# Attention kernel: transpose schedule, evacuation split between two engines, chunk-0 normalisation, start-up order and weight-piece placement

A Trainium2 kernel in raw Bass, reviewed for correctness before it was run.

## The reference

~~~python
import numpy as np
import jax
import jax.numpy as jnp
def _softmax(x, axis=-1):
    return jax.nn.softmax(x, axis=axis)
def _gelu(x):
    return jax.nn.gelu(x, approximate=True)
def _silu(x):
    return jax.nn.silu(x)
def _sigmoid(x):
    return jax.nn.sigmoid(x)
def _layernorm(x, axis=-1, eps=1e-05):
    m = jnp.mean(x, axis=axis, keepdims=True)
    v = jnp.var(x, axis=axis, keepdims=True)
    return (x - m) / jnp.sqrt(v + eps)
def _scatter_add(tgt, idx, src, axis=0):
    return tgt.at[idx].add(src)
def _segment_sum(src, seg, n):
    return jax.ops.segment_sum(src, seg, n)
kernel_name = 'mk_prb_d1_jaxref_r8_813696'
def setup_inputs(seed: int=0):
    np.random.seed(seed)
    _w = jnp.asarray
    def _L0_attn_setup():
        import jax, jax.numpy as jnp
        import numpy as np
        import math
        N_EMBED = 256
        N_HEAD = 16
        KV_PER_HEAD = 4
        N_GROUPS = N_HEAD // KV_PER_HEAD
        HEAD_DIM = N_EMBED // N_HEAD
        EPS = 1e-06
        ROPE_BASE = 10000.0
        def rope_tables(seq_len, dim):
            inv_freq = 1.0 / ROPE_BASE ** (jnp.arange(0, dim, 2, dtype=jnp.float32) / dim)
            pos = jnp.arange(seq_len, dtype=jnp.float32)
            freqs = pos[:, None] * inv_freq[None, :]
            return (jnp.cos(freqs), jnp.sin(freqs))
        def apply_rope(x, cos, sin):
            x1 = x[..., ::2]
            x2 = x[..., 1::2]
            c = cos[None, None, :, :]
            s = sin[None, None, :, :]
            r1 = x1 * c - x2 * s
            r2 = x1 * s + x2 * c
            return jnp.stack([r1, r2], axis=-1).reshape(x.shape)
        key = jax.random.key(seed)
        ks = jax.random.split(key, 10)
        B, T, C = (2, 256, N_EMBED)
        kv_dim = N_GROUPS * HEAD_DIM
        std = 0.02
        x = jax.random.normal(ks[0], (B, T, C), dtype=jnp.float32)
        Wq = jax.random.normal(ks[1], (C, C), dtype=jnp.float32) * std
        bq = jnp.zeros((C,), dtype=jnp.float32)
        Wk = jax.random.normal(ks[2], (C, kv_dim), dtype=jnp.float32) * std
        bk = jnp.zeros((kv_dim,), dtype=jnp.float32)
        Wv = jax.random.normal(ks[3], (C, kv_dim), dtype=jnp.float32) * std
        bv = jnp.zeros((kv_dim,), dtype=jnp.float32)
        Wo = jax.random.normal(ks[4], (C, C), dtype=jnp.float32) * std
        bo = jnp.zeros((C,), dtype=jnp.float32)
        alpha = jnp.ones((N_HEAD,), dtype=jnp.float32)
        return {'x': x, 'Wq': Wq, 'bq': bq, 'Wk': Wk, 'bk': bk, 'Wv': Wv, 'bv': bv, 'Wo': Wo, 'bo': bo, 'alpha': alpha}
    _L0_attn_in = _L0_attn_setup()
    def _L0_ffn_setup():
        import jax, jax.numpy as jnp
        import numpy as np
        GROUP_SIZE = 64
        def ternary_quant(w_fp32, g=GROUP_SIZE):
            w = w_fp32.astype(jnp.bfloat16)
            w_g = w.reshape(-1, g)
            scale = jnp.clip(jnp.mean(jnp.abs(w_g), axis=-1, keepdims=True), 1e-08, None)
            q = jnp.clip(jnp.round(w_g / scale), -1, 1)
            w_hat = (q * scale).reshape(w.shape)
            return w + jax.lax.stop_gradient(w_hat - w)
        def rms_norm(x):
            eps = jnp.finfo(x.dtype).eps.astype(jnp.float32)
            xf = x.astype(jnp.float32)
            inv = jax.lax.rsqrt(jnp.mean(xf * xf, axis=-1, keepdims=True) + eps)
            return (xf * inv).astype(x.dtype)
        key = jax.random.key(seed)
        k1, k2, k3 = jax.random.split(key, 3)
        B, S, D = (2, 256, 256)
        H = 4 * D
        x = jax.random.normal(k1, (B, S, D), dtype=jnp.float32).astype(jnp.bfloat16)
        w_gate_up = jax.random.normal(k2, (2 * H, D), dtype=jnp.float32) * 0.02
        w_proj = jax.random.normal(k3, (D, H), dtype=jnp.float32) * 0.02
        return {'x': x, 'w_gate_up': w_gate_up, 'w_proj': w_proj}
    _L0_ffn_in = _L0_ffn_setup()
    _d = {'L0_attn_x': _L0_attn_in['x'], 'L0_attn_Wq': _L0_attn_in['Wq'], 'L0_attn_bq': _L0_attn_in['bq'], 'L0_attn_Wk': _L0_attn_in['Wk'], 'L0_attn_bk': _L0_attn_in['bk'], 'L0_attn_Wv': _L0_attn_in['Wv'], 'L0_attn_bv': _L0_attn_in['bv'], 'L0_attn_Wo': _L0_attn_in['Wo'], 'L0_attn_bo': _L0_attn_in['bo'], 'L0_attn_alpha': _L0_attn_in['alpha'], 'L0_ffn_w_gate_up': _L0_ffn_in['w_gate_up'], 'L0_ffn_w_proj': _L0_ffn_in['w_proj']}
    _x0 = _d['L0_attn_x']
    _d['L0_attn_x'] = jax.random.normal(jax.random.fold_in(jax.random.key(seed), 1), (1, 2048, 256), dtype=_x0.dtype)
    del _x0
    return _d
def reference(L0_attn_x, L0_attn_Wq, L0_attn_bq, L0_attn_Wk, L0_attn_bk, L0_attn_Wv, L0_attn_bv, L0_attn_Wo, L0_attn_bo, L0_attn_alpha, L0_ffn_w_gate_up, L0_ffn_w_proj):
    def _L0_attn_ref(x, Wq, bq, Wk, bk, Wv, bv, Wo, bo, alpha):
        import jax, jax.numpy as jnp
        import numpy as np
        import math
        N_EMBED = 256
        N_HEAD = 16
        KV_PER_HEAD = 4
        N_GROUPS = N_HEAD // KV_PER_HEAD
        HEAD_DIM = N_EMBED // N_HEAD
        EPS = 1e-06
        ROPE_BASE = 10000.0
        def rope_tables(seq_len, dim):
            inv_freq = 1.0 / ROPE_BASE ** (jnp.arange(0, dim, 2, dtype=jnp.float32) / dim)
            pos = jnp.arange(seq_len, dtype=jnp.float32)
            freqs = pos[:, None] * inv_freq[None, :]
            return (jnp.cos(freqs), jnp.sin(freqs))
        def apply_rope(x, cos, sin):
            x1 = x[..., ::2]
            x2 = x[..., 1::2]
            c = cos[None, None, :, :]
            s = sin[None, None, :, :]
            r1 = x1 * c - x2 * s
            r2 = x1 * s + x2 * c
            return jnp.stack([r1, r2], axis=-1).reshape(x.shape)
        B, T, C = x.shape
        hd = HEAD_DIM
        q = (x @ Wq + bq).reshape(B, T, N_HEAD, hd).transpose(0, 2, 1, 3)
        k = (x @ Wk + bk).reshape(B, T, N_GROUPS, hd).transpose(0, 2, 1, 3)
        v = (x @ Wv + bv).reshape(B, T, N_GROUPS, hd).transpose(0, 2, 1, 3)
        k = jnp.repeat(k, KV_PER_HEAD, axis=1)
        v = jnp.repeat(v, KV_PER_HEAD, axis=1)
        q_hat = q / (jnp.linalg.norm(q, axis=-1, keepdims=True) + EPS)
        k_hat = k / (jnp.linalg.norm(k, axis=-1, keepdims=True) + EPS)
        factor = (alpha * math.sqrt(hd)).reshape(1, N_HEAD, 1, 1)
        q_scaled = q_hat * factor
        cos, sin = rope_tables(T, hd)
        q_r = apply_rope(q_scaled, cos, sin)
        k_r = apply_rope(k_hat, cos, sin)
        scores = jnp.einsum('bhtd,bhsd->bhts', q_r, k_r) / math.sqrt(hd)
        causal = jnp.tril(jnp.ones((T, T), dtype=bool))
        scores = jnp.where(causal[None, None], scores, -jnp.inf)
        attn = jax.nn.softmax(scores, axis=-1)
        y = jnp.einsum('bhts,bhsd->bhtd', attn, v)
        y = y.transpose(0, 2, 1, 3).reshape(B, T, C)
        return y @ Wo + bo
    def _L0_ffn_ref(x, w_gate_up, w_proj):
        import jax, jax.numpy as jnp
        import numpy as np
        GROUP_SIZE = 64
        def ternary_quant(w_fp32, g=GROUP_SIZE):
            w = w_fp32.astype(jnp.bfloat16)
            w_g = w.reshape(-1, g)
            scale = jnp.clip(jnp.mean(jnp.abs(w_g), axis=-1, keepdims=True), 1e-08, None)
            q = jnp.clip(jnp.round(w_g / scale), -1, 1)
            w_hat = (q * scale).reshape(w.shape)
            return w + jax.lax.stop_gradient(w_hat - w)
        def rms_norm(x):
            eps = jnp.finfo(x.dtype).eps.astype(jnp.float32)
            xf = x.astype(jnp.float32)
            inv = jax.lax.rsqrt(jnp.mean(xf * xf, axis=-1, keepdims=True) + eps)
            return (xf * inv).astype(x.dtype)
        wq_gu = ternary_quant(w_gate_up)
        gu = jnp.einsum('bsd,hd->bsh', x, wq_gu)
        gate, up = jnp.split(gu, 2, axis=-1)
        h = jax.nn.silu(gate) * up
        hn = rms_norm(h)
        wq_p = ternary_quant(w_proj)
        return jnp.einsum('bsh,dh->bsd', hn, wq_p)
    x = L0_attn_x
    xn = _layernorm(x, axis=-1)
    x = x + _L0_attn_ref(xn, L0_attn_Wq, L0_attn_bq, L0_attn_Wk, L0_attn_bk, L0_attn_Wv, L0_attn_bv, L0_attn_Wo, L0_attn_bo, L0_attn_alpha) + _L0_ffn_ref(xn, L0_ffn_w_gate_up, L0_ffn_w_proj)
    return x
_drawn_inputs = setup_inputs
def setup_inputs(seed=0):
    import zlib
    import numpy as np
    out = dict(_drawn_inputs(seed))
    spreads = {'L0_attn_bq': (0.0, 0.8),
     'L0_attn_bk': (0.0, 0.8),
     'L0_attn_bv': (0.0, 0.298),
     'L0_attn_bo': (0.0, 0.1),
     'L0_attn_alpha': (1.0, 0.6)}
    factors = {'L0_attn_Wq': 8.0, 'L0_attn_Wk': 8.0, 'L0_attn_Wv': 8.0}
    for name, (base, spread) in spreads.items():
        noise = np.random.default_rng([zlib.crc32(name.encode()), seed]).standard_normal(out[name].shape)
        drawn = base * np.exp(spread * noise) if base else spread * noise
        out[name] = jnp.asarray(drawn.astype(out[name].dtype))
    for name, factor in factors.items():
        out[name] = (out[name] * factor).astype(out[name].dtype)
    return out
~~~

## The kernel before

This version passed the check below.

Parts that the change does not touch are left out, as marked.

~~~python
import concourse.bass as bass
from concourse import mybir
from contextlib import ExitStack
import numpy as np
T, C = 2048, 256
HEADS, GROUPS, D = 16, 4, 16
RATIO = HEADS // GROUPS
F = 4 * C
BLK = 128
NBLK = T // BLK
CH = 512
NCH = T // CH
BPC = CH // BLK
KV = GROUPS * D
QK = C + KV
QKV = C + 2 * KV
QKH = HEADS + GROUPS
PARTS = 6
SPLIT = PARTS * D
ROWS = SPLIT + 3
HSTR = 100
LAG = 2
PRING = 3
GW = 64
WPIECE = 512
WCOLS = (2 * F // 128) * C + (C // 128) * F
NPIECE = WCOLS // WPIECE
GU_PIECES = (2 * F // 128) * C // WPIECE
PIECE_PASS = [(2, 0), (2, 1), (2, 2)] + [(3, 0)] * 2 + [(3, 1)] * 2 + [(3, 2)] * 2 + [(3, 3)] * 3
BOUND_OK = 40.0
TURN_AHEAD = [[1], []] + [[2, 3]] + [[p + 1] for p in range(3, NBLK // 2 - 1)] + [[]]
def attention_plan():
    steps = [(c, i, sb) for c in range(NCH) for i in range(RATIO) for sb in range(BPC * (c + 1))]
    plan = [("T", 0, k) for k in range(5)] + [("R", 0)]
    first = {}
    for n, (c, i, sb) in enumerate(steps):
        first.setdefault(c, n)
    for n, (c, i, sb) in enumerate(steps):
        if n == first[c] and c > 0:
            plan.append(("R", c))
        plan.append(("S", n))
        if n >= LAG:
            plan.append(("V", n - LAG))
        if c + 1 < NCH:
            left = first[c + 1] - 1 - n
            if left < 5:
                plan.append(("T", c + 1, 4 - left))
        if c > 0 and n == first[c] + 15:
            plan.append(("O", c - 1))
        if c == NCH - 1 and n in (first[c] + 56, first[c] + 58, first[c] + 60):
            plan.append(("W", (n - first[c] - 56) // 2))
    for n in range(len(steps) - LAG, len(steps)):
        plan.append(("V", n))
    return steps, plan
def layer_kernel(nc, x_d, wq_d, bq_d, wk_d, bk_d, wv_d, bv_d, wo_d, bo_d, alpha_d, wgu_d, wp_d,
                 cos_d, sin_d, out_d):
    f32, bf16, f16, i32 = mybir.dt.float32, mybir.dt.bfloat16, mybir.dt.float16, mybir.dt.int32
    ALU, ACT, AX = mybir.AluOpType, mybir.ActivationFunctionType, mybir.AxisListType
    steps, plan = attention_plan()
    NSTEP = len(steps)
    x_v = x_d.rearrange("a (n p) c -> p (a n) c", p=BLK)
    out_v = out_d.rearrange("a (n p) c -> p (a n) c", p=BLK)
    cos_v = cos_d.rearrange("(n p) d -> p n d", p=BLK)
    sin_v = sin_d.rearrange("(n p) d -> p n d", p=BLK)
    wgu_v = wgu_d.rearrange("(r p) c -> p r c", p=128)
    wp_v = wp_d.rearrange("(r p) c -> p r c", p=128)
    ctx = ExitStack()
    with ctx:
        def sb(name, shape, dt):
            return ctx.enter_context(nc.sbuf_tensor(name, shape, dt))
        def sem(name):
            return ctx.enter_context(nc.semaphore(name))
# ... lines 73 to 92 left out
        xT = stacks[:, HEADS * CH:2 * HEADS * CH].bitcast(f32).rearrange("p (a t) -> p a t", a=2)
        probs = sb("probs", [128, PRING * GROUPS * CH], f32)
        probs_v = probs[:, :].rearrange("p (r g t) -> p r g t", r=PRING, g=GROUPS)
        xn = probs[:, 0:NBLK * C].rearrange("p (n c) -> p n c", c=C)
        yraw = sb("yraw", [128, 2, CH], f32)
        ynum = sb("ynum", [128, 2, CH], f32)
        yden = sb("yden", [128, 2, CH], f32)
        ra = sb("ra", [128, BPC * QK], f32)
        rb = sb("rb", [128, BPC * QK], f32)
        w32 = sb("w32", [128, WPIECE], f32)
        wb = sb("wb", [128, WPIECE], bf16)
        wpos = sb("wpos", [128, WPIECE], bf16)
        wneg = sb("wneg", [128, WPIECE], bf16)
        wq = sb("wq", [128, WCOLS], bf16)
        identf = sb("identf", [128, 128], f32)
        identb = sb("identb", [128, 128], bf16)
        upneg = sb("upneg", [128, 128], f32)
        ones = sb("ones", [128, 1], f32)
        stats = sb("stats", [128, NBLK, 6], f32)
        mv = sb("mv", [128, NBLK, 2], f32)
        nmr = sb("nmr", [128, NBLK], f32)
        n2 = sb("n2", [128, BPC * QKH], f32)
        nva = sb("nva", [128, BPC * QKH], f32)
        nvb = sb("nvb", [128, BPC * QKH], f32)
        nvy = sb("nvy", [128, BPC * QKH], f32)
        rstd = sb("rstd", [128, NBLK], f32)
        gsum = sb("gsum", [128, WPIECE // GW], f32)
        gsc = sb("gsc", [128, WPIECE // GW], bf16)
        gthr = sb("gthr", [128, WPIECE // GW], f32)
        gthn = sb("gthn", [128, WPIECE // GW], f32)
        ash = sb("ash", [128, HEADS], f32)
        amax = sb("amax", [128, 1], f32)
        bigf = sb("bigf", [128, 1], i32)
        NHT = F // 128
        HR = 6
        SS_BANK = 1
        DLAG = 4
        hparts = stacks[:, 0:HR * 3 * CH].rearrange("p (r k t) -> p r k t", r=HR, k=3)
        fr = probs[:, :].rearrange("p (n t) -> p n t", t=CH)
        silu, hbuf, res, sq, ssum = fr[:, 0:2, :], fr[:, 2:5, :], fr[:, 5:8, :], fr[:, 8:10, :], fr[:, 10:12, :]
        pp = ctx.enter_context(nc.psum_tensor("pp", [128, 8, 512], f32))
        def pair(slot):
            return pp[:, 2 * slot:2 * slot + 2, :]
        def pair16(slot):
            return pair(slot).rearrange("p b t -> p (b t)").bitcast(bf16)
        def acc(i):
            return pp[:, 6 + i % 2, :]
        x_in = [sem(f"x_in{c}") for c in range(NCH)]
        wqkv_in, small_in, wo_in, w_in = sem("wqkv_in"), sem("small_in"), sem("wo_in"), sem("w_in")
        const_ready = sem("const_ready")
        pool_step = sem("pool_step")
        dve_step = sem("dve_step")
        rstd_ready = sem("rstd_ready")
        xn_ready = sem("xn_ready")
        xT_psum = sem("xT_psum")
        xT_ready = sem("xT_ready")
        xh_ready = sem("xh_ready")
        xl_ready = sem("xl_ready")
        qkv_psum = sem("qkv_psum")
        qkv_ready = sem("qkv_ready")
        v_ready = sem("v_ready")
        qk_biased = sem("qk_biased")
        stack_ready = sem("stack_ready")
        turned = sem("turned")
        turned_out = sem("turned_out")
        scores_ready = sem("scores_ready")
        probs_ready = sem("probs_ready")
        masked = sem("masked")
        values_done = sem("values_done")
        acc_out = sem("acc_out")
        y_in = [sem("y_in0"), sem("y_in1")]
        y_ready = sem("y_ready")
        o_psum, o_out = sem("o_psum"), sem("o_out")
        xbo_ready = sem("xbo_ready")
        w_cast = sem("w_cast")
        w_quant = sem("w_quant")
        w_turned, w_turned_out = sem("w_turned"), sem("w_turned_out")
        rm_scores, rm_done = sem("rm_scores"), sem("rm_done")
        rm_turned, rm_turned_out = sem("rm_turned"), sem("rm_turned_out")
        rm_step, rm_written = sem("rm_step"), sem("rm_written")
        big_ready = sem("big_ready")
        gate_psum, up_psum = sem("gate_psum"), sem("up_psum")
        silu_ready, h_ready, h1_ready, res_ready, h2_ready, h3_ready = (
            sem(n) for n in ("silu_ready", "h_ready", "h1_ready", "res_ready", "h2_ready", "h3_ready"))
        sq_ready, ssum_ready, ss_psum = sem("sq_ready"), sem("ssum_ready"), sem("ss_psum")
        ss_out = sem("ss_out")
        down_done = sem("down_done")
        final_ready = sem("final_ready")
        out_done = sem("out_done")
        block = ctx.enter_context(nc.Block())
        ring = []
        users = []
        s_no = t_no = o_no = w_no = 0
        for e in plan:
            if e[0] == "S":
                for p in range(2):
                    users.append((("S", e[1], p), (probs_ready, 2 * e[1] + p + 1)))
            elif e[0] == "T":
                t_no += 1
                users.append((e, (turned_out, t_no)))
            elif e[0] == "O":
                o_no += 1
                users.append((e, (o_out, o_no)))
            elif e[0] == "W":
                w_no += 1
                users.append((e, (w_turned_out, w_no)))
        SLOT = {u: k % 3 for k, (u, _) in enumerate(users)}
        FREED = {u: (users[k - 3][1] if k >= 3 else None) for k, (u, _) in enumerate(users)}
        MASKED = {}
        for n, (c, i, s) in enumerate(steps):
            if s >= BPC * c:
                MASKED[n] = len(MASKED) * 2 + 2
        LASTV = {}
        for n, (c, i, s) in enumerate(steps):
            LASTV[(c, i)] = n
        NT = 5
        PIECES = {(c, i): [] for c in range(NCH) for i in range(RATIO)}
        for k in range(NPIECE):
            PIECES[PIECE_PASS[k]].append(k)
        def offset(n):
            c, _, s = steps[n]
            return max(0, (s - BPC * c) * BLK)
        @block.sync
        def _(sp):
            for c in range(NCH):
                sp.dma_start(x[:, BPC * c:BPC * (c + 1), :], x_v[:, BPC * c:BPC * (c + 1), :]).then_inc(x_in[c], 16)
            for u in range(2):
                for t in range(2):
                    i = 2 * t + u
                    sp.dma_start(wo[64 * u:64 * u + 64, t, :],
                                 wo_d.rearrange("(g i d) n -> i g d n", i=RATIO, d=D)[i]).then_inc(wo_in, 16)
            def load_weights(k):
                if k < GU_PIECES:
                    src = wgu_v[:, 2 * k:2 * k + 2, :]
                    dst = w32[:, :].rearrange("p (r c) -> p r c", c=C)
                else:
                    j = k - GU_PIECES
                    src = wp_v[:, j // 2, (j % 2) * WPIECE:(j % 2 + 1) * WPIECE]
                    dst = w32[:, :]
                sp.dma_start(dst, src).then_inc(w_in, 16)
            load_weights(0)
            for c in range(NCH):
                for i in range(RATIO):
# ... lines 236 to 239 left out
                    sp.wait_ge(acc_out, RATIO * c + i + 1)
                    if i == 0 and c:
                        sp.wait_ge(o_psum, c)
                    half = slice(64 * (i % 2), 64 * (i % 2) + 64)
# ... lines 244 to 247 left out
                sp.dma_start(out_v[:, BPC * c:BPC * (c + 1), :], x[:, BPC * c:BPC * (c + 1), :]).then_inc(out_done, 16)
            sp.wait_ge(out_done, 16 * NCH)
        @block.gpsimd
        def _(pool):
            steps_done = [0]
            def link(ins):
                steps_done[0] += 1
                ins.then_inc(pool_step, 1)
                pool.wait_ge(pool_step, steps_done[0])
            link(nc.gpsimd.memset(identf[:], 0.0))
            link(nc.gpsimd.affine_select(out=identf[:], in_=identf[:], compare_op=ALU.not_equal, fill=1.0, base=0,
                                         pattern=[[-1, 128]], channel_multiplier=1))
            nc.gpsimd.tensor_copy(identb[:], identf[:])
            link(nc.gpsimd.memset(upneg[:], 0.0))
            nc.gpsimd.affine_select(out=upneg[:], in_=upneg[:], compare_op=ALU.is_ge, fill=-3e38, base=0,
                                    pattern=[[-1, 128]], channel_multiplier=1)
            nc.gpsimd.memset(ones[:], 1.0)
            nc.gpsimd.memset(qs[:, :, HEADS:QKH, SPLIT:ROWS], 1.0)
            nc.gpsimd.memset(vst[:, :, :, 1:2 * D:2], 1.0).then_inc(const_ready, 1)
            for c in range(NCH):
                pool.wait_ge(rstd_ready, 1 if c == 0 else 2)
                for b in range(BPC * c, BPC * (c + 1)):
                    nc.gpsimd.tensor_scalar(xn[:, b, :], x[:, b, :], rstd[:, b:b + 1], nmr[:, b:b + 1],
                                            ALU.mult, ALU.add).then_inc(xn_ready, 1)
            pool.wait_ge(small_in, 16 * 7)
            for c in range(NCH):
                pool.wait_ge(qkv_ready, BPC * (c + 1))
                nc.gpsimd.tensor_tensor(
                    vst[:, BPC * c:BPC * (c + 1), :, 0:2 * D:2],
                    qkv_v[:, BPC * c:BPC * (c + 1), QK:QKV].rearrange("p n (g d) -> p n g d", g=GROUPS),
                    bqkv[:, None, QK:QKV].broadcast_to([128, BPC, KV]).rearrange("p n (g d) -> p n g d", g=GROUPS),
                    ALU.add).then_inc(v_ready, 1)
            for c in range(1, NCH):
                rows = qkv_v[:, BPC * c:BPC * (c + 1), 0:QK]
                nc.gpsimd.tensor_tensor(rows, rows, bqkv[:, None, 0:QK].broadcast_to([128, BPC, QK]),
                                        ALU.add).then_inc(qk_biased, 1)
            for c in range(NCH):
                cols = slice(CH * c, CH * (c + 1))
                pool.wait_ge(xh_ready, CH // (2 * BLK) * (c + 1))
                nc.gpsimd.tensor_tensor(xl[:, :, cols], xT[:, :, cols], xh[:, :, cols], ALU.subtract).then_inc(xl_ready, 1)
            for n, (c, i, s) in enumerate(steps):
                if n in MASKED:
                    off = offset(n)
                    for p in range(2):
                        pool.wait_ge(probs_ready, 2 * n + p + 1)
                        v = probs_v[:, n % PRING, 2 * p:2 * p + 2, off:off + BLK]
                        nc.gpsimd.affine_select(out=v, in_=v, compare_op=ALU.is_ge, fill=0.0, base=0,
                                                pattern=[[0, 2], [1, BLK]], channel_multiplier=-1).then_inc(masked, 1)
                if s == BPC * c + BPC - 1 and i == 0:
                    nc.gpsimd.tensor_tensor(x[:, BPC * c:BPC * (c + 1), :], x[:, BPC * c:BPC * (c + 1), :],
                                            bo[:, None, :].broadcast_to([128, BPC, C]), ALU.add).then_inc(xbo_ready, 1)
            for n in range(NCH * NHT):
                c, ht = divmod(n, NHT)
                pool.wait_ge(sq_ready, n + 1)
                if ht == 0:
                    if c >= 2:
                        pool.wait_ge(ss_psum, c - 1)
                    nc.gpsimd.tensor_copy(ssum[:, c % 2, :], sq[:, n % 2, :]).then_inc(ssum_ready, 1)
                else:
                    pool.wait_ge(ssum_ready, n)
                    nc.gpsimd.tensor_tensor(ssum[:, c % 2, :], ssum[:, c % 2, :], sq[:, n % 2, :],
                                            ALU.add).then_inc(ssum_ready, 1)
        @block.scalar
        def _(act):
            act.dma_start(wqkv[:, :, 0:C], wq_d.rearrange("(a p) n -> p a n", p=128)).then_inc(wqkv_in, 16)
            act.dma_start(wqkv[:, :, C:QK], wk_d.rearrange("(a p) n -> p a n", p=128)).then_inc(wqkv_in, 16)
            act.dma_start(wqkv[:, :, QK:QKV], wv_d.rearrange("(a p) n -> p a n", p=128)).then_inc(wqkv_in, 16)
            for dst, src, w in ((bqkv[:, 0:C], bq_d, C), (bqkv[:, C:QK], bk_d, KV), (bqkv[:, QK:QKV], bv_d, KV),
                                (bo[:, :], bo_d, C), (alpha[:, :], alpha_d, HEADS)):
                act.dma_start(dst, src[None, :].broadcast_to([128, w])).then_inc(small_in, 16)
            act.dma_start(cost[:, :, :], cos_v).then_inc(small_in, 16)
            act.dma_start(sint[:, :, :], sin_v).then_inc(small_in, 16)
            def x_turned(pb):
                act.wait_ge(xT_psum, pb + 1)
                src = pp[:, pb % 2, :].rearrange("p (a t) -> p a t", a=2)
                cols = slice(2 * BLK * pb, 2 * BLK * (pb + 1))
                nc.scalar.copy(xT[:, :, cols], src).then_inc(xT_ready, 1)
                nc.scalar.copy(xh[:, :, cols], src).then_inc(xh_ready, 1)
            x_turned(0)
            for pb in range(NBLK // 2):
                for p in TURN_AHEAD[pb]:
                    x_turned(p)
                for b in (2 * pb, 2 * pb + 1):
                    act.wait_ge(qkv_psum, b + 1)
                    nc.scalar.copy(qkv_v[:, b, :], pp[:, 2 + b % 4, 0:QKV]).then_inc(qkv_ready, 1)
            for n in range(NSTEP):
                off = offset(n)
                if n >= PRING:
                    act.wait_ge(values_done, n - PRING + 1)
                for p in range(2):
                    act.wait_ge(scores_ready, 2 * n + p + 1)
                    nc.scalar.activation(probs_v[:, n % PRING, 2 * p:2 * p + 2, off:CH],
                                         pair(SLOT[("S", n, p)])[:, :, off:CH], ACT.Exp).then_inc(probs_ready, 1)
            act.wait_ge(values_done, NSTEP)
            N = NCH * NHT
            for n in range(N + 2):
                if n < N:
                    act.wait_ge(gate_psum, n + 1)
                    if n >= 2:
                        act.wait_ge(h_ready, n - 1)
                    nc.scalar.activation(silu[:, n % 2, :], pp[:, 2 * (n % 2), :], ACT.Silu).then_inc(silu_ready, 1)
                if 1 <= n <= N:
                    m = n - 1
                    act.wait_ge(h_ready, m + 1)
                    if m >= HR:
                        act.wait_ge(down_done, m - HR + 1)
                    nc.scalar.copy(hparts[:, m % HR, 0, :], hbuf[:, m % 3, :]).then_inc(h1_ready, 1)
                    if m >= 2:
                        act.wait_ge(ssum_ready, m - 1)
                    nc.scalar.activation(sq[:, m % 2, :], hbuf[:, m % 3, :], ACT.Square).then_inc(sq_ready, 1)
                if n >= 2:
                    m = n - 2
                    act.wait_ge(res_ready, m + 1)
                    nc.scalar.copy(hparts[:, m % HR, 1, :], res[:, m % 3, :]).then_inc(h2_ready, 1)
        @block.vector
        def _(dve):
# ... lines 364 to 368 left out
            def rsqrt(y, v, a, b):
                link(nc.vector.tensor_single_scalar(b.bitcast(i32), v.bitcast(i32), 1, ALU.logical_shift_right))
                link(nc.vector.tensor_scalar(y.bitcast(i32), b.bitcast(i32), -1.0, float(0x5f3759df), ALU.mult, ALU.add))
                for _ in range(3):
                    link(nc.vector.tensor_tensor(a, y, y, ALU.mult))
                    link(nc.vector.scalar_tensor_tensor(out=b, in0=a, scalar=-0.5, in1=v, op0=ALU.mult, op1=ALU.mult))
                    link(nc.vector.scalar_tensor_tensor(out=y, in0=b, scalar=1.5, in1=y, op0=ALU.add, op1=ALU.mult))
            def statistics(b0, b1):
                for c in range(b0 // BPC, b1 // BPC):
                    dve.wait_ge(x_in[c], 16)
# ... lines 379 to 386 left out
                nc.vector.scalar_tensor_tensor(out=nmr[:, b0:b1], in0=mv[:, b0:b1, 0], scalar=-1.0, in1=rstd[:, b0:b1],
                                               op0=ALU.mult, op1=ALU.mult).then_inc(rstd_ready, 1)
            def guard():
                link(nc.vector.scalar_tensor_tensor(out=ash[:, :], in0=alpha[:, :], scalar=-1.0, in1=alpha[:, :],
# ... lines 391 to 401 left out
            NH = BPC * QKH
# ... lines 403 to 443 left out
            def rope_c(c):
                if c:
                    dve.wait_ge(turned, NT * c)
                def slots(h0, h1, first, last, stride=1):
                    s = qs[:, :, h0:h1, 0:SPLIT].rearrange("p n h (s d) -> p n h s d", d=D)
                    return [s[:, :, :, k, :] for k in range(first, last + 1, stride)]
                val, rest = heads(ra), heads(rb)
                q, k = slice(0, HEADS), slice(HEADS, QKH)
                q1, q2, q3 = slots(0, HEADS, 0, 2), slots(0, HEADS, 3, 4), slots(0, HEADS, 5, 5)
                k1, k2, k3 = slots(HEADS, QKH, 1, 5, 2), slots(HEADS, QKH, 2, 4, 2), slots(HEADS, QKH, 0, 0)
                nc.vector.tensor_copy(q1[0], val[:, :, q, :])
                link(nc.vector.tensor_copy(k1[0], val[:, :, k, :]))
                nc.vector.tensor_tensor(rest[:, :, q, :], val[:, :, q, :], q1[0], ALU.subtract)
                link(nc.vector.tensor_tensor(rest[:, :, k, :], val[:, :, k, :], k1[0], ALU.subtract))
                nc.vector.tensor_copy(q2[0], rest[:, :, q, :])
                link(nc.vector.tensor_copy(k2[0], rest[:, :, k, :]))
                nc.vector.tensor_tensor(q3[0], rest[:, :, q, :], q2[0], ALU.subtract)
                nc.vector.tensor_tensor(k3[0], rest[:, :, k, :], k2[0], ALU.subtract)
                for d, s in ((q1[1], q1[0]), (q1[2], q1[0]), (q2[1], q2[0]), (k1[1], k1[0]), (k1[2], k1[0]), (k2[1], k2[0])):
                    ins = nc.vector.tensor_copy(d, s)
                ins.then_inc(stack_ready, 1)
            def turn_out(c, k, src):
                if k == 0:
                    return nc.vector.tensor_copy(
                        kst[0:ROWS, :, CH * c:CH * (c + 1)].rearrange("p g (n t) -> p n g t", n=BPC),
                        src[0:ROWS, :].rearrange("p (n g t) -> p n g t", n=BPC, g=GROUPS))
                tb = k - 1
                return nc.vector.tensor_copy(qst[0:ROWS, c % 2, :, BLK * tb:BLK * (tb + 1)],
                                             src[0:ROWS, :].rearrange("p (h t) -> p h t", h=HEADS))
            def quantise(k):
                G = WPIECE // GW
                dve.wait_ge(w_in, 16 * (k + 1))
                if k:
                    dve.wait_ge(w_quant, k)
                def g3(t):
                    return t.rearrange("p (g w) -> p g w", w=GW)
                nc.vector.tensor_copy(wb[:, :], w32[:, :]).then_inc(w_cast, 1)
                dve.wait_ge(w_cast, k + 1)
                link(nc.vector.tensor_reduce(gsum[:, :], g3(wb[:, :]), AX.X, ALU.add, apply_absolute_value=True))
                link(nc.vector.tensor_scalar(gsc[:, :], gsum[:, :], 1.0 / GW, None, ALU.mult))
                link(nc.vector.tensor_scalar(gsc[:, :], gsc[:, :], 1e-8, None, ALU.max))
                link(nc.vector.tensor_scalar(gthr[:, :], gsc[:, :], 257.0 / 512.0, None, ALU.mult))
                link(nc.vector.tensor_scalar(gthn[:, :], gthr[:, :], -1.0, None, ALU.mult))
                nc.vector.tensor_tensor(g3(wpos[:, :]), g3(wb[:, :]), gthr[:, :, None].broadcast_to([128, G, GW]), ALU.is_gt)
                link(nc.vector.tensor_tensor(g3(wneg[:, :]), g3(wb[:, :]), gthn[:, :, None].broadcast_to([128, G, GW]), ALU.is_lt))
                link(nc.vector.tensor_tensor(wpos[:, :], wpos[:, :], wneg[:, :], ALU.subtract))
                link(nc.vector.tensor_tensor(g3(wpos[:, :]), g3(wpos[:, :]), gsc[:, :, None].broadcast_to([128, G, GW]), ALU.mult))
                link(nc.vector.tensor_tensor(wneg[:, :], wpos[:, :], wb[:, :], ALU.subtract))
                nc.vector.tensor_tensor(wq[:, WPIECE * k:WPIECE * (k + 1)], wb[:, :], wneg[:, :], ALU.add).then_inc(w_quant, 1)
            def normalise(c, t):
                for k in range(2):
                    dve.wait_ge(y_in[k], 64 * c + 32 * (t + 1))
                link(nc.vector.reciprocal(yden[:, t, :], yden[:, t, :]))
                nc.vector.tensor_tensor(ynum[:, t, :], ynum[:, t, :], yden[:, t, :], ALU.mult).then_inc(y_ready, 1)
            def row_maxima(c):
                links = [2 if c == tb == 0 else 3 for tb in range(BPC)]
# ... lines 500 to 504 left out
                with nc.vector.Fori(0, GROUPS) as g:
                    with nc.vector.Fori(0, RATIO) as i:
                        for tb in range(BPC):
# ... lines 508 to 514 left out
                            dve.wait_ge(rm_scores, g * (RATIO * BPC) + i * BPC + (base + tb + 1))
                            then(nc.vector.tensor_tensor(rb[:, 0:BLK], s[:, width - BLK:width], upneg[:, :], ALU.add))
                            then(nc.vector.tensor_reduce(m[:, 0:1], rb[:, 0:BLK], AX.X, ALU.max, negate=True))
                            if width > BLK:
                                then(nc.vector.tensor_reduce(m[:, 1:2], s[:, 0:width - BLK], AX.X, ALU.max, negate=True))
                                nc.vector.tensor_tensor(m[:, 0:1], m[:, 0:1], m[:, 1:2], ALU.min).then_inc(rm_done, 1)
                            else:
                                nc.vector.tensor_copy(m[:, 2:3], m[:, 0:1]).then_inc(rm_done, 1)
                            dve.wait_ge(rm_done, g * (RATIO * BPC) + i * BPC + (base + tb + 2))
                            then(nc.vector.tensor_copy(parts[:, 0:1], m[:, 0:1]))
                            then(nc.vector.tensor_tensor(m[:, 1:2], m[:, 0:1], parts[:, 0:1], ALU.subtract))
                            then(nc.vector.tensor_copy(parts[:, 1:2], m[:, 1:2]))
                            then(nc.vector.tensor_tensor(parts[:, 2:3], m[:, 1:2], parts[:, 1:2], ALU.subtract))
                            nc.vector.tensor_copy(qs[:, tb, bass.ds(g * RATIO + i, 1), SPLIT:ROWS],
                                                  parts[:, None, :]).then_inc(rm_written, 1)
                            dve.wait_ge(rm_written, g * (RATIO * BPC) + i * BPC + (base + tb + 1))
                for tb in range(BPC):
                    dve.wait_ge(rm_turned, BPC * c + tb + 1)
                    turn_out(c, tb + 1, pair16(2)).then_inc(rm_turned_out, 1)
            def inverse_rms(c):
                dve.wait_ge(ss_psum, c + 1)
                msq, inv, a, b = n2[:, 0:BPC], nvy[:, 0:BPC], nva[:, 0:BPC], nvb[:, 0:BPC]
                nc.vector.tensor_scalar(msq, pp[:, SS_BANK, 0:BPC], 1.0 / F, float(np.finfo(np.float32).eps),
                                        ALU.mult, ALU.add).then_inc(ss_out, 1)
                dve.wait_ge(ss_out, c + 1)
                rsqrt(inv, msq, a, b)
            def final(c):
                dve.wait_ge(down_done, NHT * (c + 1))
                for tb in range(BPC):
                    xb = x[:, BPC * c + tb, :]
                    ins = nc.vector.scalar_tensor_tensor(out=xb, in0=pp[:, 4 + tb, 0:C], scalar=nvy[:, tb:tb + 1],
                                                         in1=xb, op0=ALU.mult, op1=ALU.add)
                ins.then_inc(final_ready, 1)
            statistics(0, BPC)
            statistics(BPC, NBLK)
            dve.wait_ge(small_in, 16 * 7)
            guard()
            dve.wait_ge(const_ready, 1)
            rope_a(0)
            rope_b(0)
            rope_c(0)
            big = nc.vector.value_load(bigf[0:1, 0:1], min_val=0, max_val=1)
            t_no = w_no = 0
            for e in plan:
                if e[0] == "T":
                    _, c, k = e
                    if c == 1 and k == 0:
                        dve.wait_ge(xl_ready, NCH)
                    t_no += 1
                    dve.wait_ge(turned, t_no)
                    turn_out(c, k, pair16(SLOT[e])).then_inc(turned_out, 1)
                elif e[0] == "R":
                    c = e[1]
                    with nc.vector.If(big > 0):
                        row_maxima(c)
                elif e[0] == "S":
                    if e[1] == 0:
                        rope_a(1)
                elif e[0] == "O":
                    c = e[1]
                    dve.wait_ge(xbo_ready, c + 1)
                    dve.wait_ge(o_psum, c + 1)
                    rows = x[:, BPC * c:BPC * (c + 1), :]
                    nc.vector.tensor_tensor(rows, pair(SLOT[e]).rearrange("p b (n c) -> p (b n) c", c=C), rows,
                                            ALU.add).then_inc(o_out, 1)
                elif e[0] == "W":
                    u = e[1]
                    dve.wait_ge(w_turned, u + 1)
# ... lines 583 to 612 left out
            nc.vector.tensor_tensor(rows, pair(2).rearrange("p b (n c) -> p (b n) c", c=C), rows,
                                    ALU.add).then_inc(o_out, 1)
            N = NCH * NHT
            for n in range(N + 3):
                if n % NHT == 2 and n > NHT:
                    inverse_rms(n // NHT - 1)
                if n < N:
# ... lines 620 to 624 left out
                    nc.vector.tensor_tensor(hbuf[:, n % 3, :], silu[:, n % 2, :], pp[:, 2 * (n % 2) + 1, :],
                                            ALU.mult).then_inc(h_ready, 1)
                if 1 <= n <= N:
                    m = n - 1
# ... lines 629 to 633 left out
                if n >= 3:
                    m = n - 3
                    dve.wait_ge(h2_ready, m + 1)
                    nc.vector.tensor_tensor(hparts[:, m % HR, 2, :], res[:, m % 3, :], hparts[:, m % HR, 1, :],
                                            ALU.subtract).then_inc(h3_ready, 1)
                if n % NHT == 3 and n > NHT and n < N:
                    final(n // NHT - 1)
            final(NCH - 1)
        @block.tensor
        def _(pe):
            mm = nc.tensor.matmul
            def x_turn(pb):
                if pb >= 2:
                    pe.wait_ge(xh_ready, pb - 1)
                pe.wait_ge(xn_ready, 2 * pb + 2)
                for a in range(2):
                    for b in range(2):
                        ins = nc.tensor.transpose(pp[:, pb % 2, (2 * a + b) * BLK:(2 * a + b + 1) * BLK],
                                                  xn[:, 2 * pb + b, 128 * a:128 * (a + 1)], identf[:, :])
                ins.then_inc(xT_psum, 1)
            pe.wait_ge(const_ready, 1)
            x_turn(0)
            pe.wait_ge(wqkv_in, 48)
            for pb in range(NBLK // 2):
                for p in TURN_AHEAD[pb]:
                    x_turn(p)
                pe.wait_ge(xT_ready, pb + 1)
                for b in (2 * pb, 2 * pb + 1):
                    if b >= 4:
                        pe.wait_ge(qkv_ready, b - 3)
                    for a in range(2):
                        ins = mm(pp[:, 2 + b % 4, 0:QKV], xT[:, a, BLK * b:BLK * (b + 1)], wqkv[:, a, :],
                                 start=a == 0, stop=a == 1)
                    ins.then_inc(qkv_psum, 1)
# ... lines 668 to 674 left out
            def row_scores(c):
                base = c * HEADS * BPC
                with nc.tensor.Fori(0, GROUPS) as g:
                    with nc.tensor.Fori(0, RATIO) as i:
                        for tb in range(BPC):
# ... lines 680 to 687 left out
                            ins.then_inc(rm_scores, 1)
                pe.wait_ge(rm_written, base + HEADS * BPC)
                for tb in range(BPC):
                    if tb:
                        pe.wait_ge(rm_turned_out, BPC * c + tb)
                    turn(c, tb + 1, pair16(2)).then_inc(rm_turned, 1)
                pe.wait_ge(rm_turned_out, BPC * (c + 1))
            def out_projection(c, dst):
                pe.wait_ge(wo_in, 64)
                pe.wait_ge(y_ready, 2 * (c + 1))
                for tb in range(BPC):
                    for t in range(2):
                        ins = mm(dst[:, tb // 2, C * (tb % 2):C * (tb % 2 + 1)], ynum[:, t, BLK * tb:BLK * (tb + 1)],
                                 wo[:, t, :], start=t == 0, stop=t == 1)
                ins.then_inc(o_psum, 1)
            pe.wait_ge(xh_ready, NBLK // 2)
            pe.wait_ge(qkv_ready, NBLK)
            for e in plan:
                kind = e[0]
                if kind in "TOW":
                    if FREED[e]:
                        pe.wait_ge(*FREED[e])
                if kind == "T":
                    _, c, k = e
                    pe.wait_ge(stack_ready, c + 1)
                    turn(c, k, pair16(SLOT[e])).then_inc(turned, 1)
                elif kind == "R":
                    c = e[1]
                    pe.wait_ge(turned_out, NT * (c + 1))
                    with nc.tensor.If(big > 0):
                        if c:
                            n0 = min(n for n, st in enumerate(steps) if st[0] == c)
                            pe.wait_ge(probs_ready, 2 * n0)
                        row_scores(c)
                elif kind == "S":
                    n = e[1]
                    c, i, s = steps[n]
                    off = offset(n)
                    for p in range(2):
# ... lines 727 to 729 left out
                        for j in range(2):
                            g = 2 * p + j
                            ins = mm(pair(SLOT[u])[:, j, off:CH], kst[0:ROWS, g, BLK * s:BLK * (s + 1)],
                                     qst[0:ROWS, c % 2, RATIO * g + i, off:CH], start=True, stop=True)
                        ins.then_inc(scores_ready, 1)
# ... lines 735 to 767 left out
            pe.wait_ge(w_turned_out, 3)
            pe.wait_ge(xl_ready, NCH)
            def sum_squares(c):
                pe.wait_ge(ssum_ready, NHT * (c + 1))
# ... lines 772 to 815 left out
_INS = ["x", "Wq", "bq", "Wk", "bk", "Wv", "bv", "Wo", "bo", "alpha"]
# ... lines 817 to 822 left out
def kernel(**inputs):
# ... lines 824 to 831 left out
    for name, a in [(n, inputs[n]) for n in names] + [("cos", cos), ("sin", sin)]:
        a = _np.ascontiguousarray(a)
        arrays[f"in_{name}_dram"] = a
        args.append(nc.dram_tensor(f"in_{name}_dram", a.shape, _mybir.dt.from_np(a.dtype), kind="ExternalInput").ap())
    out = nc.dram_tensor("out_0_dram", (1, T, C), _mybir.dt.float32, kind="ExternalOutput").ap()
# ... lines 837 to 840 left out
~~~

## The change

The change shortens the start-up and smooths the hand-over between query chunks. VectorE normalises the first four row blocks itself, so TensorE can start before GpSimd joins. ScalarE pre-loads its Exp table with a dummy activation and takes two of the five transposed-stack evacuations for chunks 0 and 1. The transposes for chunk 1 run together once chunk 0's values are done, those for chunks 2 and 3 are spread over every second step, and weight quantisation is pulled out of the last pass.

~~~diff
--- before.py
+++ after.py
@@ -19,33 +19,37 @@
 SPLIT = PARTS * D
 ROWS = SPLIT + 3
 HSTR = 100
 LAG = 2
+T_LEFT = [10, 8, 6, 4, 2]
 PRING = 3
 GW = 64
 WPIECE = 512
 WCOLS = (2 * F // 128) * C + (C // 128) * F
 NPIECE = WCOLS // WPIECE
 GU_PIECES = (2 * F // 128) * C // WPIECE
-PIECE_PASS = [(2, 0), (2, 1), (2, 2)] + [(3, 0)] * 2 + [(3, 1)] * 2 + [(3, 2)] * 2 + [(3, 3)] * 3
+PIECE_PASS = [(2, 0), (2, 1), (2, 2)] + [(3, 0)] * 3 + [(3, 1)] * 3 + [(3, 2)] * 3
 BOUND_OK = 40.0
 TURN_AHEAD = [[1], []] + [[2, 3]] + [[p + 1] for p in range(3, NBLK // 2 - 1)] + [[]]
 def attention_plan():
     steps = [(c, i, sb) for c in range(NCH) for i in range(RATIO) for sb in range(BPC * (c + 1))]
     plan = [("T", 0, k) for k in range(5)] + [("R", 0)]
     first = {}
     for n, (c, i, sb) in enumerate(steps):
         first.setdefault(c, n)
+    last0 = first[1] - 1
     for n, (c, i, sb) in enumerate(steps):
         if n == first[c] and c > 0:
             plan.append(("R", c))
         plan.append(("S", n))
-        if n >= LAG:
+        if n >= LAG and n - LAG != last0 and n - LAG != last0 - 1:
             plan.append(("V", n - LAG))
-        if c + 1 < NCH:
+        if n == last0:
+            plan += [("V", n - 1), ("V", n)] + [("T", 1, k) for k in range(5)]
+        elif 0 < c < NCH - 1:
             left = first[c + 1] - 1 - n
-            if left < 5:
-                plan.append(("T", c + 1, 4 - left))
+            if left in T_LEFT:
+                plan.append(("T", c + 1, T_LEFT.index(left)))
         if c > 0 and n == first[c] + 15:
             plan.append(("O", c - 1))
         if c == NCH - 1 and n in (first[c] + 56, first[c] + 58, first[c] + 60):
             plan.append(("W", (n - first[c] - 56) // 2))
@@ -107,8 +111,9 @@
         identf = sb("identf", [128, 128], f32)
         identb = sb("identb", [128, 128], bf16)
         upneg = sb("upneg", [128, 128], f32)
         ones = sb("ones", [128, 1], f32)
+        warm = sb("warm", [128, 1], f32)
         stats = sb("stats", [128, NBLK, 6], f32)
         mv = sb("mv", [128, NBLK, 2], f32)
         nmr = sb("nmr", [128, NBLK], f32)
         n2 = sb("n2", [128, BPC * QKH], f32)
@@ -138,13 +143,13 @@
         def acc(i):
             return pp[:, 6 + i % 2, :]
         x_in = [sem(f"x_in{c}") for c in range(NCH)]
         wqkv_in, small_in, wo_in, w_in = sem("wqkv_in"), sem("small_in"), sem("wo_in"), sem("w_in")
-        const_ready = sem("const_ready")
+        ones_ready, const_ready = sem("ones_ready"), sem("const_ready")
         pool_step = sem("pool_step")
         dve_step = sem("dve_step")
         rstd_ready = sem("rstd_ready")
-        xn_ready = sem("xn_ready")
+        xn_dve, xn_ready = sem("xn_dve"), sem("xn_ready")
         xT_psum = sem("xT_psum")
         xT_ready = sem("xT_ready")
         xh_ready = sem("xh_ready")
         xl_ready = sem("xl_ready")
@@ -154,8 +159,9 @@
         qk_biased = sem("qk_biased")
         stack_ready = sem("stack_ready")
         turned = sem("turned")
         turned_out = sem("turned_out")
+        turned_out_act = sem("turned_out_act")
         scores_ready = sem("scores_ready")
         probs_ready = sem("probs_ready")
         masked = sem("masked")
         values_done = sem("values_done")
@@ -181,16 +187,20 @@
         out_done = sem("out_done")
         block = ctx.enter_context(nc.Block())
         ring = []
         users = []
-        s_no = t_no = o_no = w_no = 0
+        t_no = o_no = w_no = 0
+        BY_ACT = [("T", c, k) for c in (0, 1) for k in (1, 3)]
         for e in plan:
             if e[0] == "S":
                 for p in range(2):
                     users.append((("S", e[1], p), (probs_ready, 2 * e[1] + p + 1)))
             elif e[0] == "T":
-                t_no += 1
-                users.append((e, (turned_out, t_no)))
+                if e in BY_ACT:
+                    users.append((e, (turned_out_act, BY_ACT.index(e) + 1)))
+                else:
+                    t_no += 1
+                    users.append((e, (turned_out, t_no)))
             elif e[0] == "O":
                 o_no += 1
                 users.append((e, (o_out, o_no)))
             elif e[0] == "W":
@@ -211,8 +221,14 @@
             PIECES[PIECE_PASS[k]].append(k)
         def offset(n):
             c, _, s = steps[n]
             return max(0, (s - BPC * c) * BLK)
+        def turn_out(copy, c, k, src):
+            if k == 0:
+                return copy(kst[0:ROWS, :, CH * c:CH * (c + 1)].rearrange("p g (n t) -> p n g t", n=BPC),
+                            src[0:ROWS, :].rearrange("p (n g t) -> p n g t", n=BPC, g=GROUPS))
+            tb = k - 1
+            return copy(qst[0:ROWS, c % 2, :, BLK * tb:BLK * (tb + 1)], src[0:ROWS, :].rearrange("p (h t) -> p h t", h=HEADS))
         @block.sync
         def _(sp):
             for c in range(NCH):
                 sp.dma_start(x[:, BPC * c:BPC * (c + 1), :], x_v[:, BPC * c:BPC * (c + 1), :]).then_inc(x_in[c], 16)
@@ -253,20 +269,20 @@
             def link(ins):
                 steps_done[0] += 1
                 ins.then_inc(pool_step, 1)
                 pool.wait_ge(pool_step, steps_done[0])
+            nc.gpsimd.memset(ones[:], 1.0).then_inc(ones_ready, 1)
             link(nc.gpsimd.memset(identf[:], 0.0))
             link(nc.gpsimd.affine_select(out=identf[:], in_=identf[:], compare_op=ALU.not_equal, fill=1.0, base=0,
                                          pattern=[[-1, 128]], channel_multiplier=1))
             nc.gpsimd.tensor_copy(identb[:], identf[:])
             link(nc.gpsimd.memset(upneg[:], 0.0))
             nc.gpsimd.affine_select(out=upneg[:], in_=upneg[:], compare_op=ALU.is_ge, fill=-3e38, base=0,
                                     pattern=[[-1, 128]], channel_multiplier=1)
-            nc.gpsimd.memset(ones[:], 1.0)
             nc.gpsimd.memset(qs[:, :, HEADS:QKH, SPLIT:ROWS], 1.0)
             nc.gpsimd.memset(vst[:, :, :, 1:2 * D:2], 1.0).then_inc(const_ready, 1)
-            for c in range(NCH):
-                pool.wait_ge(rstd_ready, 1 if c == 0 else 2)
+            for c in range(1, NCH):
+                pool.wait_ge(rstd_ready, 2 if c == 1 else 3)
                 for b in range(BPC * c, BPC * (c + 1)):
                     nc.gpsimd.tensor_scalar(xn[:, b, :], x[:, b, :], rstd[:, b:b + 1], nmr[:, b:b + 1],
                                             ALU.mult, ALU.add).then_inc(xn_ready, 1)
             pool.wait_ge(small_in, 16 * 7)
@@ -316,8 +332,10 @@
                                 (bo[:, :], bo_d, C), (alpha[:, :], alpha_d, HEADS)):
                 act.dma_start(dst, src[None, :].broadcast_to([128, w])).then_inc(small_in, 16)
             act.dma_start(cost[:, :, :], cos_v).then_inc(small_in, 16)
             act.dma_start(sint[:, :, :], sin_v).then_inc(small_in, 16)
+            act.wait_ge(ones_ready, 1)
+            nc.scalar.activation(warm[:, :], ones[:, :], ACT.Exp)
             def x_turned(pb):
                 act.wait_ge(xT_psum, pb + 1)
                 src = pp[:, pb % 2, :].rearrange("p (a t) -> p a t", a=2)
                 cols = slice(2 * BLK * pb, 2 * BLK * (pb + 1))
@@ -329,10 +347,20 @@
                     x_turned(p)
                 for b in (2 * pb, 2 * pb + 1):
                     act.wait_ge(qkv_psum, b + 1)
                     nc.scalar.copy(qkv_v[:, b, :], pp[:, 2 + b % 4, 0:QKV]).then_inc(qkv_ready, 1)
+            def share_turned(c):
+                for e in BY_ACT:
+                    if e[1] == c:
+                        if c == 1:
+                            act.wait_ge(xl_ready, NCH)
+                        act.wait_ge(turned, NT * c + e[2] + 1)
+                        turn_out(nc.scalar.copy, c, e[2], pair16(SLOT[e])).then_inc(turned_out_act, 1)
+            share_turned(0)
             for n in range(NSTEP):
                 off = offset(n)
+                if steps[n] == (1, 0, 0):
+                    share_turned(1)
                 if n >= PRING:
                     act.wait_ge(values_done, n - PRING + 1)
                 for p in range(2):
                     act.wait_ge(scores_ready, 2 * n + p + 1)
@@ -461,16 +489,8 @@
                 nc.vector.tensor_tensor(k3[0], rest[:, :, k, :], k2[0], ALU.subtract)
                 for d, s in ((q1[1], q1[0]), (q1[2], q1[0]), (q2[1], q2[0]), (k1[1], k1[0]), (k1[2], k1[0]), (k2[1], k2[0])):
                     ins = nc.vector.tensor_copy(d, s)
                 ins.then_inc(stack_ready, 1)
-            def turn_out(c, k, src):
-                if k == 0:
-                    return nc.vector.tensor_copy(
-                        kst[0:ROWS, :, CH * c:CH * (c + 1)].rearrange("p g (n t) -> p n g t", n=BPC),
-                        src[0:ROWS, :].rearrange("p (n g t) -> p n g t", n=BPC, g=GROUPS))
-                tb = k - 1
-                return nc.vector.tensor_copy(qst[0:ROWS, c % 2, :, BLK * tb:BLK * (tb + 1)],
-                                             src[0:ROWS, :].rearrange("p (h t) -> p h t", h=HEADS))
             def quantise(k):
                 G = WPIECE // GW
                 dve.wait_ge(w_in, 16 * (k + 1))
                 if k:
@@ -529,9 +549,9 @@
                                                   parts[:, None, :]).then_inc(rm_written, 1)
                             dve.wait_ge(rm_written, g * (RATIO * BPC) + i * BPC + (base + tb + 1))
                 for tb in range(BPC):
                     dve.wait_ge(rm_turned, BPC * c + tb + 1)
-                    turn_out(c, tb + 1, pair16(2)).then_inc(rm_turned_out, 1)
+                    turn_out(nc.vector.tensor_copy, c, tb + 1, pair16(2)).then_inc(rm_turned_out, 1)
             def inverse_rms(c):
                 dve.wait_ge(ss_psum, c + 1)
                 msq, inv, a, b = n2[:, 0:BPC], nvy[:, 0:BPC], nva[:, 0:BPC], nvb[:, 0:BPC]
                 nc.vector.tensor_scalar(msq, pp[:, SS_BANK, 0:BPC], 1.0 / F, float(np.finfo(np.float32).eps),
@@ -545,25 +565,29 @@
                     ins = nc.vector.scalar_tensor_tensor(out=xb, in0=pp[:, 4 + tb, 0:C], scalar=nvy[:, tb:tb + 1],
                                                          in1=xb, op0=ALU.mult, op1=ALU.add)
                 ins.then_inc(final_ready, 1)
             statistics(0, BPC)
-            statistics(BPC, NBLK)
+            dve.wait_ge(rstd_ready, 1)
+            for b in range(BPC):
+                nc.vector.tensor_scalar(xn[:, b, :], x[:, b, :], rstd[:, b:b + 1], nmr[:, b:b + 1],
+                                        ALU.mult, ALU.add).then_inc(xn_dve, 1)
+            statistics(BPC, 2 * BPC)
             dve.wait_ge(small_in, 16 * 7)
             guard()
+            statistics(2 * BPC, NBLK)
             dve.wait_ge(const_ready, 1)
             rope_a(0)
             rope_b(0)
             rope_c(0)
             big = nc.vector.value_load(bigf[0:1, 0:1], min_val=0, max_val=1)
-            t_no = w_no = 0
             for e in plan:
                 if e[0] == "T":
                     _, c, k = e
                     if c == 1 and k == 0:
                         dve.wait_ge(xl_ready, NCH)
-                    t_no += 1
-                    dve.wait_ge(turned, t_no)
-                    turn_out(c, k, pair16(SLOT[e])).then_inc(turned_out, 1)
+                    if e not in BY_ACT:
+                        dve.wait_ge(turned, NT * c + k + 1)
+                        turn_out(nc.vector.tensor_copy, c, k, pair16(SLOT[e])).then_inc(turned_out, 1)
                 elif e[0] == "R":
                     c = e[1]
                     with nc.vector.If(big > 0):
                         row_maxima(c)
@@ -644,9 +668,12 @@
             mm = nc.tensor.matmul
             def x_turn(pb):
                 if pb >= 2:
                     pe.wait_ge(xh_ready, pb - 1)
-                pe.wait_ge(xn_ready, 2 * pb + 2)
+                if 2 * pb < BPC:
+                    pe.wait_ge(xn_dve, 2 * pb + 2)
+                else:
+                    pe.wait_ge(xn_ready, 2 * pb + 2 - BPC)
                 for a in range(2):
                     for b in range(2):
                         ins = nc.tensor.transpose(pp[:, pb % 2, (2 * a + b) * BLK:(2 * a + b + 1) * BLK],
                                                   xn[:, 2 * pb + b, 128 * a:128 * (a + 1)], identf[:, :])
@@ -712,9 +739,11 @@
                     pe.wait_ge(stack_ready, c + 1)
                     turn(c, k, pair16(SLOT[e])).then_inc(turned, 1)
                 elif kind == "R":
                     c = e[1]
-                    pe.wait_ge(turned_out, NT * (c + 1))
+                    pe.wait_ge(turned_out, sum(e not in BY_ACT for e in plan if e[0] == "T" and e[1] <= c))
+                    if c < 2:
+                        pe.wait_ge(turned_out_act, 2 * (c + 1))
                     with nc.tensor.If(big > 0):
                         if c:
                             n0 = min(n for n, st in enumerate(steps) if st[0] == c)
                             pe.wait_ge(probs_ready, 2 * n0)
~~~

## The check

The check is the build for the chip, then a run in the instruction-level simulator with its race detector on. The run must end, and the outputs must be finite and agree with the reference within bounds. The ways it can end:

A. it passes
B. a data race: two accesses to the same memory (SBUF, PSUM or DRAM) that nothing orders, a PSUM bank conflict among them
C. a semaphore race: a wait that different increments can meet, or an increment or clear that is not ordered with a wait and can change what the wait sees
D. deadlock or hang: instructions wait on each other for ever, whether the build finds the cycle, the simulator stops, or the run times out
E. NaN or inf turns up in an output or on the way
F. wrong values: finite, but they differ from the reference by more than the check allows
G. a read of memory that was never written or still holds another tile's data, or an access out of bounds
H. the build refuses the kernel: no space, an operand or instruction that the hardware rules do not allow, or a check of the builder such as low-precision accumulation
I. the chip stops the program with an error

## The review, before the run

**Plan.** The steps number 16, 32, 48 and 64 per chunk, so `last0` is 15. V13 comes from the normal rule at n=15, and V14 and V15 from the new branch. The rule skips V14 and V15 at n=16 and 17, so each V occurs once and in order. T(2,k) falls at n=37, 39, 41, 43, 45 and T(3,k) at 85 to 93. Each T occurs once.

**PSUM ring.** There are still 20 T users, so later O and W slots do not move.
- T(0,0..4) take slots 0, 1, 2, 0, 1. T(0,3) waits `turned_out` 1 and T(0,4) waits `turned_out_act` 1. S(0,1) waits `turned_out_act` 2.
- T(1,0) is user 37 in slot 1, freed by S(14,1). T(1,3) waits `turned_out` 4 and T(1,4) waits `turned_out_act` 3. S(16,0), S(16,1) and S(17,0) wait `turned_out` 5, `turned_out_act` 4 and `turned_out` 6.
- ScalarE and VectorE therefore evacuate different bank pairs at the same time, and TensorE rewrites a pair only after its own reader has signalled.

**Semaphore counts.** VectorE raises `turned_out` 3, 3, 5, 5 times per chunk. The wait at R uses `sum(e not in BY_ACT ...)`, giving 3, 6, 11, 16. `turned_out_act` is waited at 2 and then 4. Each semaphore has one incrementing engine. `NT * c + k + 1` matches TensorE's order of `turned`.

**Writes to `qst`.** Half 1 shares memory with `xT`. ScalarE waits `xl_ready` for NCH before its chunk-1 copies, which covers GpSimd's reads. Its wait on `turned` covers the QKV matmuls. VectorE keeps its own `xl_ready` wait at k=0. Score matmuls follow both waits at R, so they see the writes of both engines. Overwrites of half 0 by T(2,k) and half 1 by T(3,k) come after a TensorE transpose that follows all older score reads.

**Deadlock at n=15/16.** ScalarE calls `share_turned(1)` only after all chunk-0 Exps. T(1,1) needs `probs_ready` 31 and T(1,2) needs 32, both already given. V14 and V15 need only chunk-0 Exps and masks. T(1,3) needs VectorE's T(1,0), which follows V15's evacuation and does not depend on a later Exp. ScalarE then waits `values_done` 14, which TensorE has already passed. No cycle.

**Start-up.** Three `statistics` calls give `rstd_ready` 3; GpSimd waits 2 for chunk 1 and 3 for chunks 2 and 3. VectorE waits for its own `rstd_ready` before reading `nmr`. `xn_dve` reaches 4 and is waited at 2 and 4. `xn_ready` reaches 12 and is waited at 2 to 12. GpSimd's later `x += bo` on chunk 0 is ordered after VectorE's read through `xn_dve`, TensorE, ScalarE and `probs_ready`. The Exp writes over `xn` in `probs` follow every transpose that reads it.

**Small items.** `ones` is written first and signalled by `ones_ready`; its later readers are still covered by `const_ready`. `warm` is write-only and costs 4 bytes per partition. For k of 1 or more, both `turn_out` operands are [99, 16, 128]. ScalarE may read bf16 from PSUM, and a bf16-to-bf16 copy loses nothing. `PIECE_PASS` still has 12 entries for `NPIECE` 12, and all pieces now come before the W transposes.

**Least trusted place.** T(2,0) moves from n=43 to n=37, ahead of V36 to V41 in VectorE's order. TensorE waits `stack_ready` 3 for it, so `rope_c(2)` must be issued by V35. Its call is in lines not shown. The old schedule put T(1,0) after V9, so `rope_c(1)` ran in or before the opening of pass (0,2). The same pass-based rule puts `rope_c(2)` at V31 to V33, in time. Only a different rule for later chunks, placing it at the end of pass (1,2) (V39), would deadlock.

Chances: A 81%, B 4%, C 1%, D 8%, E 1%, F 2%, G 1%, H 2%, I 0%.

Forecast: A

## The result

The version passed the check.

## Why

**Counts after the split.** `BY_ACT` moves T(0,1), T(0,3), T(1,1) and T(1,3) to ScalarE, so VectorE raises `turned_out` 3, 3, 5 and 5 times in the four chunks. TensorE's wait at R is rebuilt as `sum(e not in BY_ACT for e in plan if e[0] == "T" and e[1] <= c)`, giving 3, 6, 11, 16, and `turned_out_act` is waited at 2 and 4. Had `NT * (c + 1)` stayed, TensorE at R(0) would wait for 5 with only 3 raised. The next raise is VectorE's T(1,0), later in the plan, which needs a `turned` that TensorE raises after R(0): a deadlock (not run).

**PSUM pairs.** `FREED` names the right semaphore for each user. T(0,4) waits `turned_out_act` 1, T(1,3) waits `turned_out` 4, T(1,4) waits `turned_out_act` 3, and S(16,0), S(16,1), S(17,0) wait `turned_out` 5, `turned_out_act` 4, `turned_out` 6. Counting all T users on one semaphore would have let TensorE rewrite a pair on the other engine's signal, or wait too long.

**Half 1 of `qst` over `xT`.** GpSimd reads `xT` for `xl`. VectorE's `dve.wait_ge(xl_ready, NCH)` does not order ScalarE's T(1,1) copy, so `share_turned` has its own `act.wait_ge(xl_ready, NCH)`. Without it nothing in the lines shown would order that copy after the subtraction (not run); the waits of the value matmuls, which may do so through `masked`, are left out. T(1,3) would still follow VectorE's T(1,0), because TensorE waits `turned_out` 4 before that transpose.

**Chunk boundary.** The plan puts V14, V15 and the five T(1,k) after S(15). ScalarE calls `share_turned(1)` before its Exp of step 16. TensorE's order is T(1,·), then R(1), then S(16). If the call stood after that Exp, ScalarE would wait for scores that come after R(1), while R(1) waits for `turned_out_act` 4 from the call (not run).

**Start-up.** Three `statistics` calls raise `rstd_ready` to 3, and GpSimd waits `2 if c == 1 else 3`. Keeping 2 for chunk 2 would read `rstd` and `nmr` before the third call is known to be done (not run). VectorE waits `rstd_ready` 1 before using its own `nmr`. The Trainium skill (VectorE: DVE Perf Modes) says the pipeline drain does not make a same-engine read-after-write safe, so that wait is needed. `xn_dve` reaches 4 for waits of 2 and 4; `xn_ready` reaches 12 for waits of 2 to 12.

**Earlier T(2,0).** It moves from n=43 to n=37, behind V35 in TensorE's order, and waits `stack_ready` 3. The call of `rope_c(2)` is in left-out lines. The pass shows that it comes early enough, since a call at V39 would have deadlocked. It does not show where the call stands.

**Not settled.** The row-maximum branch probably did not run. Scores are bounded by |alpha|, `BOUND_OK` is 40, and `alpha` is drawn as exp of 0.6 times a normal. The guard's test itself is partly left out, so this rests on the drawn values. The branch's changed `turn_out` call is then covered only by the build and by reading. The new waits at R stand before the `If`, so they did run.

## On a chip

The pass does not show that the change saves time. The dummy Exp aims at the table load, which the Trainium skill (ScalarE: Activation LUTs) puts at about 2.7 µs per switch of set, but no timing is shown. The same page measures the chip's Exp as off by up to 165 ULP; nothing shown tells whether the simulator models that error.

## The review in hindsight

The forecast was right. The deciding step was counting the two evacuation semaphores against every wait on them, with numbers such as "S(16,0), S(16,1) and S(17,0) wait `turned_out` 5, `turned_out_act` 4 and `turned_out` 6", and then walking the boundary at n=15/16 engine by engine.

It also put its doubt in a sensible place, T(2,0) against `rope_c(2)`, and named a placement that would deadlock, though any call behind T(2,0) in VectorE's order would. The pass agrees with its conclusion, though "The same pass-based rule puts `rope_c(2)` at V31 to V33" remains a guess about lines left out.

Two gaps are real but small. The review checked the waits at R without saying that the row-maximum branch behind them is probably never entered with these inputs, so a pass tests those waits but hardly the branch. It also called the copy "bf16-to-bf16" although the declaration of `qst` is left out; the printed bitcasts show a bf16 source, and a 2-byte buffer only for `stacks`.

## What to carry to other kernels

When part of the work behind one semaphore moves to a second engine, recount every wait on the old semaphore, including those in barriers and ring bookkeeping, and look for ordering that the first engine's queue used to give for free. For each engine that writes a reused buffer, check that its writes are ordered after that buffer's last reader, by a wait of its own or by a chain of waits that can be named. When a schedule moves a consumer earlier, find the producer's place in the other engine's order and check that it still comes first.
